# A change to a kernel

A Trainium2 kernel in raw Bass. Each change is traced through the code before it is run; then its result is given, and at the end why.

## The inputs

The reference program's inputs, by name, type and shape:

~~~text
x: float32 [1250, 1024]
src: int32 [20000]
dst: int32 [20000]
L0_gnn_W: float32 [4, 1024, 256]
L0_gnn_a_l: float32 [4, 256]
L0_gnn_a_r: float32 [4, 256]
L0_ffn_rail_maker: float32 [4, 64, 16, 16]
L0_ffn_rail_up_proj: float32 [4, 64, 64, 16]
L0_ffn_w_cproj: float32 [1024, 16384]
L1_gnn_W: float32 [1024, 1024]
L1_gnn_b: float32 [1024]
L1_ffn_w1s: float32 [1024, 256]
L1_ffn_w2s: float32 [1024, 256]
L1_ffn_w3s: float32 [256, 1024]
L1_ffn_W1: float32 [8, 1024, 256]
L1_ffn_W2: float32 [8, 1024, 256]
L1_ffn_W3: float32 [8, 256, 1024]
L1_ffn_Wg: float32 [1024, 8]
~~~

## The kernel

This version passes the check below. Parts that the changes do not touch are left out, as marked.

~~~python
from contextlib import ExitStack
import concourse.bass as bass
from concourse import mybir
F32 = mybir.dt.float32
F32R = mybir.dt.float32r
F16 = mybir.dt.float16
I32 = mybir.dt.int32
U16 = mybir.dt.uint16
ALU = mybir.AluOpType
ACT = mybir.ActivationFunctionType
AX = mybir.AxisListType
NODES = 1250
# ... lines 13 to 15 left out
P = 125
TILES = NODES // P
# ... lines 18 to 22 left out
BANK = 512
# ... lines 24 to 26 left out
PAIRS = RAILS // 2
EXPERTS = 8
INTER = 256
SLOT = 128
SLOTS = (NODES - EXPERTS) // SLOT + EXPERTS
# ... lines 32 to 69 left out
def opening(nc, ident, room, counts, ct, cnt, deg, indeg, X_all, x, w, a_l, a_r, z_d, el, er, src, dst, maker, up, combs, scales, spare, eps):
# ... lines 71 to 73 left out
    with ExitStack() as ctx:
# ... lines 75 to 87 left out
        begin, before = c.sb("begin", [TILES, 1], F32), c.sb("before", [TILES, TILES], F32)
# ... lines 89 to 116 left out
        ps_t = c.ps("ps_t", [128, 3, BANK])
# ... lines 118 to 130 left out
        x_turned, xt_set, z_sum, z_set = c.sem("x_turned"), c.sem("xt_set"), c.sem("z_sum"), c.sem("z_set")
# ... lines 132 to 139 left out
        with nc.Block() as block:
            @block.sync
            def _(sp):
# ... lines 143 to 147 left out
                sp.dma_start(up_c, up.rearrange("(o r) j h k -> (r j) o (h k)", r=8)).then_inc(weights_in, 16)
# ... lines 149 to 168 left out
            def _(pool):
                nc.gpsimd.memset(ident[:], 0.0).then_inc(ident_zero, 1)
                pool.wait_ge(ident_zero, 1)
                nc.gpsimd.affine_select(out=ident[:], in_=ident[:], compare_op=ALU.not_equal, fill=1.0, base=0,
# ... lines 173 to 196 left out
            def _(dve):
# ... lines 198 to 275 left out
                def comb_scales():
# ... lines 277 to 284 left out
                    nc.vector.tensor_scalar(scales["gelu"][:], two[:].bitcast(F32), 2.0 ** -COMB_UP / XN_UP, None, ALU.mult)
# ... lines 286 to 343 left out
            def _(pe):
                def turn(t):
                    pe.wait_ge(xn_set, t + 1)
                    if t >= 1:
                        pe.wait_ge(tu_ready, t)
                    for k in range(KT):
                        mm = nc.tensor.transpose(ps_t[:, k // 4, (k % 4) * 128:(k % 4) * 128 + P], xn[:, k * 128:(k + 1) * 128],
                                                 ident[0:P, 0:P])
                    mm.then_inc(x_turned, 1)
                def combine():
                    pe.wait_ge(spread_set, 2)
                    for o in range(OCTETS):
                        if o >= 3:
                            pe.wait_ge(comb_set, o - 2)
                        for h in range(HEADS):
                            mm = nc.tensor.matmul(ps_t[:, o % 3, h * 128:(h + 1) * 128],
# ... lines 360 to 374 left out
                nc.tensor.transpose(ps_z[0:2 * GROUPS, 0, 0:P], ends[:], ident[0:P, 0:P]).then_inc(ends_turned, 1)
                pe.wait_ge(ends_set, 1)
                nc.tensor.transpose(ps_z[0:TILES, 1, 0:2 * GROUPS], ends_col[:, 0:1].broadcast_to((2 * GROUPS, TILES)),
                                    ident[0:2 * GROUPS, 0:2 * GROUPS]).then_inc(ends_out, 1)
# ... lines 379 to 382 left out
                for t in range(TILES):
# ... lines 384 to 398 left out
                    if t == 0:
                        combine()
                        pe.wait_ge(comb_set, OCTETS)
                        turn(0)
                    pe.wait_ge(xt_set, t + 1)
                    half_z(t, 0)
                    pe.wait_ge(f_ready, t + 1)
                    for j in range(TILES):
                        mm = nc.tensor.transpose(ps_t[0:P, j // 4, (j % 4) * P:(j % 4 + 1) * P],
                                                 count_f[:, j * P:(j + 1) * P], ident[0:P, 0:P])
                    mm.then_inc(turned, 1)
                    half_z(t, 1)
                    if t + 1 < TILES:
                        turn(t + 1)
            @block.scalar
            def _(act):
# ... lines 415 to 417 left out
                def x_copy(t):
# ... lines 419 to 421 left out
                    for h in range(2):
                        cp = nc.scalar.copy(xt[t % 2][:, 4 * h:4 * h + 4, :],
                                            ps_t[:, h, :].rearrange("p (k f) -> p k f", f=128)[:, :, 0:P])
                    cp.then_inc(xt_set, 1)
                def z_copy(t, half):
# ... lines 427 to 430 left out
                    nc.scalar.copy(z[:, half * BANK:(half + 1) * BANK], ps_z[:, half, :]).then_inc(z_set, 1)
# ... lines 432 to 443 left out
                for t in range(TILES):
# ... lines 445 to 449 left out
                    if t == 0:
                        for o in range(OCTETS):
                            act.wait_ge(comb_sum, o + 1)
                            nc.scalar.copy(comb[:, o, :], ps_t[:, o % 3, :]).then_inc(comb_set, 1)
# ... lines 454 to 462 left out
                    for a, b in ((0, 4), (4, 8), (8, TILES)):
                        cp = nc.scalar.copy(ct[:, a:b, t * P:(t + 1) * P], ps_t[0:P, a // 4, 0:(b - a) * P]
# ... lines 465 to 473 left out
def attention(nc, X, ident, ct, cnt, z_d, el, er, deg, dis, stat_parts, spare, mean_var, std, rstd, eps):
# ... lines 475 to 480 left out
    with ExitStack() as ctx:
# ... lines 482 to 493 left out
        with ExitStack() as inner:
# ... lines 495 to 498 left out
            with nc.Block() as block:
# ... lines 500 to 532 left out
                def _(act):
                    def take_rows(n, row, h):
                        act.wait_ge(rows_turned, n + 1)
                        for a, w in ((0, 4), (4, 4), (8, TILES - 8)):
                            cp = nc.scalar.copy(row[:, h, a * P:(a + w) * P], ps_row[n % 2][0:P, a // 4, 0:w * P])
# ... lines 538 to 554 left out
                def _(pe):
                    def spread(n, col, h):
                        if n >= 2:
                            pe.wait_ge(rows_set, n - 1)
                        for t in range(TILES):
                            mm = nc.tensor.transpose(ps_row[n % 2][:, t // 4, (t % 4) * P:(t % 4 + 1) * P],
                                                     col[:, t, h:h + 1].broadcast_to((P, 128)), ident[0:P, 0:P])
# ... lines 562 to 577 left out
        def bank(g, d):
            return (g * HALF_T + d) % BANKS
        with nc.Block() as block:
            @block.vector
            def _(dve):
# ... lines 583 to 596 left out
                def take(g):
                    h, half = g // 2, g % 2
                    dve.wait_ge(used, (g + 1) * TILES)
                    a = bank(g, 0)
# ... lines 601 to 611 left out
                    for d in range(HALF_T):
                        b = bank(g, d)
# ... lines 614 to 667 left out
            def _(pe):
                pe.wait_ge(ones_set, 1)
                for m, (h, half, s) in enumerate(body):
# ... lines 671 to 674 left out
                    for d in range(HALF_T):
# ... lines 676 to 678 left out
                        mm = nc.tensor.matmul(ps_o[:, bank(g, d), 0:ZW], wt[m % DEEP][:, d * P:(d + 1) * P],
                                              zh[:, h, s, :], start=(s == 0), stop=(s == TILES - 1))
                    mm.then_inc(used, 1)
def rails(nc, X, mean_var, rstd, ident, combs, scales, cproj, stat_parts, w_land, row, next_scales, w_next, bias, std, eps, rooms, xt_d):
# ... lines 683 to 687 left out
    UNITS = PAIRS // 2
# ... lines 689 to 696 left out
    PARTS = ((0, 0, 2), (2, 4, 5), (0, 2, 4))
    TOP = {"b12": 0, "b11": 1, "b22": 2, "b21": 3}
    END = UNITS - 1
# ... lines 700 to 703 left out
    A_TURN = (0, 1, 0, 1, 2, 3, 2, 3)
    W_TURN = (0, 1, 2, 3, 2, 3, 4, 5)
    with ExitStack() as ctx:
# ... lines 707 to 770 left out
        with nc.Block() as block:
            @block.sync
            def _(sp):
# ... lines 774 to 817 left out
                def body(u, left):
# ... lines 819 to 832 left out
                    if left == 1:
                        sp.wait_ge(xs_in[0], 128 * UNITS - 64)
                        sp.wait_ge(xs_in[1], 128 * UNITS)
# ... lines 836 to 873 left out
            def _(act):
                def x_hi(t):
# ... lines 876 to 878 left out
                    nc.scalar.copy(by_four(stage[t % STAGES]["hi"]), turned(t)).then_inc(xt_hi_set, 1)
# ... lines 880 to 888 left out
                def gelu(name, j, before, room, junk_of):
                    bank, lo, hi = PARTS[j]
                    act.wait_ge(h_sum, before + j + 1)
                    if j == 0 and room is not None:
                        act.wait_ge(a_lo_set, room)
                    if j == 0 and junk_of is not None:
                        act.wait_ge(summed, junk_of)
                    if hi - lo == 2:
                        source = ps[:, 5 + bank:7 + bank, 0:2 * W].rearrange("p a (h f) -> p a h f", h=2)
                        to = raw[name][:, :, lo * P:hi * P].rearrange("p (a h) f -> p a h f", a=2)
                    else:
                        source = ps[:, 5 + bank, 0:HEADS * P].rearrange("p (h f) -> p h f", h=HEADS)
                        to = raw[name][:, :, lo * P:hi * P]
                    nc.scalar.activation(to, source, ACT.Gelu, scale=scales["gelu"][:, 0:1]).then_inc(gelu_set[name], 1)
# ... lines 903 to 926 left out
                def end_a_hi(p):
                    n, turn = 7 * END + p, 7 * END + A_TURN[p]
# ... lines 929 to 959 left out
                gelu("a11", 0, 0, None, None)
                gelu("a11", 1, 0, None, None)
                x_hi(TILES - 1)
                a_hi(0, 0, 0, 0)
                gelu("a11", 2, 0, None, None)
                a_hi(0, 0, 0, 1)
                w_hi(0, 1, 0)
                for j in range(3):
                    gelu("a21", j, 3, None, None)
                def body(u, b, left):
                    for q in range(7):
                        if q < 6:
                            a_hi(u, q + 1, b, 0)
                            a_hi(u, q + 1, b, 1)
                            if isinstance(u, int) and u == 0 and q == 0:
                                for j in range(3):
                                    gelu("a22", j, 6, None, None)
# ... lines 977 to 987 left out
                        if q == 1:
                            for j in range(3):
                                gelu("a12", j, 12 * u + 9, 14 * u + 2, 4 * u + 4)
                        if q == 2:
                            w_sum("b12", u + 1, "a21", 14 * u + 8)
                        if q == 4:
                            for j in range(3):
                                gelu("a21", j, 12 * u + 12, 14 * u + 8, 4 * u + 5)
                            w_sum("b11", u + 1, "a22", 14 * u + 12)
                        if q == 5:
                            for j in range(3):
                                gelu("a11", j, 12 * u + 15, 14 * u + 14, None)
                            w_sum("b22", u + 1, "a22", 14 * u + 12)
                        if q == 6:
                            for j in range(3):
                                gelu("a22", j, 12 * u + 18, 14 * u + 12, 4 * u + 7)
# ... lines 1004 to 1008 left out
                for j in range(3):
                    gelu("a12", j, 12 * END + 9, 14 * END + 2, 4 * END + 4)
# ... lines 1011 to 1019 left out
            def _(dve):
# ... lines 1021 to 1061 left out
                def end_a_lo(p):
                    part, turn = hid[(p + 1) % 2], 7 * END + A_TURN[p]
                    for piece in range(2):
                        dve.wait_ge(a_hi_set, 2 * turn + piece + 1)
# ... lines 1066 to 1293 left out
            def _(pe):
                pe.sem_inc(acc_sum, 10)
                def turn(t):
                    pe.wait_ge(xn_set, t + 1)
                    if t == 4:
                        pe.wait_ge(xt_lo_set, 1)
                    if t >= HALF_T:
                        pe.wait_ge(xt_lo_set, max(HALF_T, t - 1))
                    for k in range(KT):
                        mm = nc.tensor.transpose(ps[:, turn_bank(t) + k // 4, (k % 4) * P:(k % 4 + 1) * P],
                                                 xn[t % 2][:, k * 128:(k + 1) * 128], ident[0:P, 0:P])
                    mm.then_inc(xt_turned, 1)
                def hidden(name, j, before, turns):
                    pair, half = BLOCK[name]
                    bank, lo, hi = PARTS[j]
# ... lines 1309 to 1313 left out
                    for h in range(HEADS):
                        at = 5 + bank + (h // 2 if hi - lo == 2 else 0)
# ... lines 1316 to 1347 left out
                for t in range(TILES - 1):
                    turn(t)
# ... lines 1350 to 1352 left out
                turn(TILES - 1)
# ... lines 1354 to 1396 left out
def graph_layer(nc, X, mean_var, rstd, ident, w_part, row, scales, counts, dis, indeg, combs, stat_parts, std, eps, own_w1g, own_w2, Wg, w1s, w2s):
# ... lines 1398 to 1400 left out
    with ExitStack() as ctx:
# ... lines 1402 to 1440 left out
        with nc.Block() as block:
            @block.sync
            def _(sp):
# ... lines 1444 to 1448 left out
                sp.dma_start(own_w1g[:, :, INTER:INTER + EXPERTS], Wg.rearrange("(k p) f -> p k f", p=128)).then_inc(shared_in, 16)
                sp.dma_start(own_w1g[:, :, 0:INTER], w1s.rearrange("(k p) f -> p k f", p=128)).then_inc(shared_in, 16)
# ... lines 1451 to 1470 left out
            def _(act):
                def x_hi(t):
# ... lines 1473 to 1475 left out
                    for a in range(2):
                        cp_ = nc.scalar.copy(xt[t % 2]["hi"][:, 4 * a:4 * a + 4, :], ps_x[a][:, :, 0:P])
                    cp_.then_inc(xt_hi_set, 1)
                def count_hi(j):
# ... lines 1480 to 1482 left out
                    nc.scalar.copy(cp[j % RING][:], cnt[j % RING][:]).then_inc(c_hi_set, 1)
                def big_high():
                    act.wait_ge(big_set, 1)
                    nc.scalar.copy(big_hi[:], big[:]).then_inc(big_hi_set, 1)
                def pick_copy(half):
                    act.wait_ge(picked, half + 1)
                    nc.scalar.copy(h_pick[:, half, :], ps_x[half][0:PICKS].rearrange("p a f -> p (a f)")).then_inc(h_pick_set, 1)
# ... lines 1490 to 1515 left out
            def _(dve):
# ... lines 1517 to 1574 left out
                nc.vector.tensor_copy(own[:], ident[0:P, 0:P]).then_inc(own_set, 1)
# ... lines 1576 to 1631 left out
            def _(pe):
                def turn(t):
                    pe.wait_ge(xn_set, t + 1)
                    if t >= 1:
                        pe.wait_ge(xt_lo_set, t)
                    for k in range(KT):
                        mm = nc.tensor.transpose(ps_x[k // 4][:, k % 4, 0:P], xn[t % 2][:, k * 128:(k + 1) * 128],
                                                 ident[0:P, 0:P])
                    mm.then_inc(turned, 1)
                turn(0)
                for t in range(TILES):
                    pe.wait_ge(xt_lo_set, t + 1)
                    if t + 1 < TILES:
                        turn(t + 1)
# ... lines 1646 to 1687 left out
                    nc.tensor.matmul(ps_z[(TILES + j) % 3][:, half * BANK:(half + 1) * BANK], big_lo[:, j * P:(j + 1) * P],
                                     h_pick[:, half, :], start=False, stop=True).then_inc(summed, 1)
                for j in range(TILES):
                    pe.wait_ge(c_hi_set, j + 1)
                    aggregate(j, 0)
                    if j == 0:
                        pick_out(0)
                        aggregate(0, 1)
                        pick_out(1)
                        pe.wait_ge(big_lo_set, 1)
                        add_low(0, 0)
                        continue
                    if j == 1:
                        add_low(0, 1)
                    add_low(j, 0)
                    aggregate(j, 1)
                    add_low(j, 1)
def experts(nc, X, mean_var, rstd, ident, own_w1g, own_w2, w3s, W1, W2, W3, xn_d, out):
    TE = [P, TILES, EXPERTS]
    RING = 3
    XN = 3
    with ExitStack() as ctx:
        c = Core(nc, ctx, "ffn")
        logits = c.sb("logits", TE, F32)
        tokens, slot_expert = c.sb("tokens", [SLOT, SLOTS], I32), c.sb("slot_expert", [1, SLOTS], I32)
        xn = [c.sb(f"xn{k}", [P, DIM], F32) for k in range(XN)]
        xt = [c.sb(f"xt{k}", [128, KT, SLOT], F32) for k in range(2)]
        own_w3 = c.sb("own_w3", [128, 2, DIM], F32)
        w12 = [c.sb(f"w12_{k}", [128, KT, 2 * INTER], F32) for k in range(RING)]
        w3 = [c.sb(f"w3_{k}", [128, 2, DIM], F32) for k in range(RING)]
        gelu_f = [c.sb(f"gelu{k}", [SLOT, INTER], F32) for k in range(2)]
        gate_f = [c.sb(f"gate{k}", [SLOT, INTER], F32) for k in range(2)]
        own_gt = c.sb("own_gt", [128, TILES, 2, P], F32)
        gt = [c.sb(f"gt{k}", [128, 2, SLOT], F32) for k in range(2)]
        xg = [c.sb(f"xg{k}", [SLOT, DIM], F32) for k in range(2)]
        res = [c.sb(f"res{k}", [SLOT, DIM], F32) for k in range(2)]
        best, best_key = c.sb("best", [P, TILES], F32), c.sb("best_key", [P, TILES], F32)
        rank_i, rank = c.sb("rank_i", TE, I32), c.sb("rank", TE, F32)
        is_best, key, hot = c.sb("is_best", TE, F32), c.sb("key", TE, F32), c.sb("hot", TE, F32)
        upper, ones = c.sb("upper", [P, P], F32), c.sb("ones", [P, P], F32)
        cum = c.sb("cum", [P, TILES + 1, EXPERTS], F32)
        level_i, level = c.sb("level_i", [P, EXPERTS, TILES], I32), c.sb("level", [P, EXPERTS, TILES], F32)
        above = c.sb("above", [P, EXPERTS, TILES], F32)
        slots, upto, base = [c.sb(n, [P, EXPERTS], F32) for n in ("slots", "upto", "base")]
        order_i, order = c.sb("order_i", [P, EXPERTS, EXPERTS], I32), c.sb("order", [P, EXPERTS, EXPERTS], F32)
        counted = c.sb("counted", [P, EXPERTS, EXPERTS], F32)
        place1, place2, place3 = c.sb("place1", TE, F32), c.sb("place2", TE, F32), c.sb("place3", TE, F32)
        pos, pos_i = c.sb("pos", [P, TILES], F32), c.sb("pos_i", [P, TILES], I32)
        slot_i, slot = c.sb("slot_i", [1, SLOTS, EXPERTS], I32), c.sb("slot", [1, SLOTS, EXPERTS], F32)
        past = c.sb("past", [1, SLOTS, EXPERTS], F32)
        of_slot = c.sb("of_slot", [1, SLOTS], F32)
        node_i, node1 = c.sb("node_i", [P, TILES], I32), c.sb("node1", [P, TILES], F32)
        lane_i, lane = c.sb("lane_i", [P, SLOT], I32), c.sb("lane", [P, SLOT], F32)
        first_i, first = c.sb("first_i", [P, SLOTS], I32), c.sb("first", [P, SLOTS], F32)
        low_i, high_i = c.sb("low_i", [P, TILES], I32), c.sb("high_i", [P, TILES], I32)
        low, high = c.sb("low", [P, TILES], F32), c.sb("high", [P, TILES], F32)
        in_lane, in_slot = c.sb("in_lane", [P, TILES, SLOT], F32), c.sb("in_slot", [P, TILES, SLOTS], F32)
        put = c.sb("put", [P, TILES, SLOTS], F32)
        nobody, token_f = c.sb("nobody", [SLOT, SLOTS], F32), c.sb("token_f", [SLOT, SLOTS], F32)
# ... lines 1747 to 1752 stand in the diff
        xn_set, xn_stored = c.sem("xn_set"), [c.sem(f"xn_stored{k}") for k in range(XN)]
        turned, xt_set, up_sum = c.sem("turned"), c.sem("xt_set"), c.sem("up_sum")
        gelu_set, logits_set, gate_set = c.sem("gelu_set"), c.sem("logits_set"), c.sem("gate_set")
        g_turned, gt_set, y_sum, y_taken = c.sem("g_turned"), c.sem("gt_set"), c.sem("y_sum"), c.sem("y_taken")
        xs_stored = [c.sem(f"xs_stored{k}") for k in range(TILES)]
        blank, xg_in = c.sem("blank"), [c.sem(f"xg_in{k}") for k in range(2)]
        out_stored = [c.sem(f"out_stored{k}") for k in range(2)]
        made, upper_set, step, hot_set, ranked = [c.sem(n) for n in ("made", "upper_set", "step", "hot_set", "ranked")]
        put_set, slot_set = c.sem("put_set"), c.sem("slot_set")
        placed, tokens_set = c.sem("placed"), c.sem("tokens_set")
        UNITS = TILES + SLOTS
        with nc.Block() as block:
            @block.sync
            def _(sp):
                sp.dma_start(own_w3[:], w3s.rearrange("(k p) f -> p k f", p=128)).then_inc(own_in, 16)
                for t in range(TILES):
                    sp.wait_ge(xn_set, t + 1)
                    rows_to(sp, xn_d[t * P:(t + 1) * P, :], xn[t % XN][:], xn_stored[t % XN])
                sp.wait_ge(slot_set, 1)
                sources = [w.rearrange("e (k p) f -> e p k f", p=128) for w in (W1, W2, W3)]
                def load(s):
                    r = s % RING
                    which = sp.value_load(slot_expert[0:1, s:s + 1], min_val=0, max_val=EXPERTS - 1)
                    if s >= RING:
                        sp.wait_ge(up_sum, TILES + s - RING + 1)
                    sp.dma_start(w12[r][:, :, 0:INTER], sources[0][which]).then_inc(up_in[r], 16)
                    sp.dma_start(w12[r][:, :, INTER:2 * INTER], sources[1][which]).then_inc(up_in[r], 16)
                    if s >= RING:
                        sp.wait_ge(y_sum, 2 * (TILES + s - RING) + 2)
                    sp.dma_start(w3[r][:], sources[2][which]).then_inc(down_in[r], 16)
                for s in range(SLOTS):
                    load(s)
            @block.gpsimd
            def _(pool):
                nc.gpsimd.iota(rank_i[:], [[0, TILES], [-1, EXPERTS]], base=EXPERTS, channel_multiplier=0).then_inc(made, 1)
                nc.gpsimd.iota(level_i[:], [[0, EXPERTS], [SLOT, TILES]], base=0, channel_multiplier=0).then_inc(made, 1)
                nc.gpsimd.iota(order_i[:], [[-1, EXPERTS], [1, EXPERTS]], base=0, channel_multiplier=0).then_inc(made, 1)
                nc.gpsimd.iota(slot_i[:], [[1, SLOTS], [0, EXPERTS]], base=0, channel_multiplier=0).then_inc(made, 1)
                nc.gpsimd.iota(node_i[:], [[P, TILES]], base=1, channel_multiplier=1).then_inc(made, 1)
                nc.gpsimd.iota(lane_i[:], [[1, SLOT]], base=0, channel_multiplier=0).then_inc(made, 1)
                nc.gpsimd.iota(first_i[:], [[SLOT, SLOTS]], base=0, channel_multiplier=0).then_inc(made, 1)
                nc.gpsimd.memset(ones[:], 1.0).then_inc(made, 1)
                pool.wait_ge(made, 8)
                nc.gpsimd.affine_select(out=upper[:], in_=ones[:], compare_op=ALU.is_gt, fill=0.0, base=0,
                                        pattern=[[1, P]], channel_multiplier=-1).then_inc(upper_set, 1)
                for b in range(2):
                    nc.gpsimd.memset(xg[b][:], 0.0).then_inc(blank, 1)
                pool.wait_ge(blank, 2)
                for k in range(XN):
                    pool.wait_ge(xn_stored[k], 32 * ((TILES - 1 - k) // XN + 1))
                pool.wait_ge(tokens_set, 1)
                def gather(s):
                    if s >= 2:
                        pool.wait_ge(turned, 2 * (TILES + s - 2) + 2)
                    nc.gpsimd.indirect_dma_start(out=xg[s % 2][:], out_offset=None, in_=xn_d,
                                                 in_offset=bass.IndirectOffsetOnAxis(ap=tokens[:, s:s + 1], axis=0),
                                                 bounds_check=NODES - 1, oob_is_err=False).then_inc(xg_in[s % 2], 16)
                def scatter(s):
                    pool.wait_ge(y_taken, 2 * (TILES + s) + 2)
                    nc.gpsimd.indirect_dma_start(out=out, out_offset=bass.IndirectOffsetOnAxis(ap=tokens[:, s:s + 1], axis=0),
                                                 in_=res[s % 2][:], in_offset=None, bounds_check=NODES - 1,
                                                 oob_is_err=False, compute_op=ALU.add).then_inc(out_stored[s % 2], 16)
                gather(0)
                gather(1)
                for t in range(TILES):
                    pool.wait_ge(xs_stored[t], 32)
                gather(2)
                for s in range(SLOTS):
                    if s + 3 < SLOTS:
                        gather(s + 3)
                    scatter(s)
                for b in range(2):
                    pool.wait_ge(out_stored[b], 16 * ((SLOTS - 1 - b) // 2 + 1))
            @block.scalar
            def _(act):
                def x_copy(u):
                    n = P if u < TILES else SLOT
                    for h in range(2):
                        act.wait_ge(turned, 2 * u + h + 1)
                        if u >= 2:
                            act.wait_ge(up_sum, u - 1)
                        nc.scalar.copy(xt[u % 2][:, 4 * h:4 * h + 4, 0:n], ps_t[h][:, :, 0:n]).then_inc(xt_set, 1)
                def gelu(u):
                    n = P if u < TILES else SLOT
                    act.wait_ge(up_sum, u + 1)
                    if u >= 2:
                        act.wait_ge(gate_set, u - 1)
                    nc.scalar.activation(gelu_f[u % 2][0:n, :], ps_a[u % 2][0:n, 0:INTER], ACT.Gelu).then_inc(gelu_set, 1)
# ... lines 1841 to 1859 stand in the diff
                for t in range(TILES):
                    store(t)
                x_copy(TILES)
                gelu(TILES)
                x_copy(TILES + 1)
                for u in range(TILES, UNITS):
                    g_copy(u)
                    if u + 1 < UNITS:
                        gelu(u + 1)
                    if u + 2 < UNITS:
                        x_copy(u + 2)
            @block.vector
            def _(dve):
                n = [0]
                def chain(ins):
                    n[0] += 1
                    ins.then_inc(step, 1)
                    dve.wait_ge(step, n[0])
                def bc(a, shape, axis):
                    return a.unsqueeze(axis).broadcast_to(shape)
                def normalise(t):
                    if t >= XN:
                        dve.wait_ge(turned, 2 * (t - XN) + 2)
                        dve.wait_ge(xn_stored[t % XN], 32 * (t // XN))
                    nc.vector.tensor_scalar(xn[t % XN][:], X[:, t, :], mean_var[:, t, 0:1], rstd[:, t:t + 1],
                                            ALU.subtract, ALU.mult).then_inc(xn_set, 1)
                def gate(u):
                    m = P if u < TILES else SLOT
                    dve.wait_ge(gelu_set, u + 1)
                    if u < TILES:
                        nc.vector.tensor_copy(logits[:, u, :], ps_a[u % 2][0:P, INTER:INTER + EXPERTS]).then_inc(logits_set, 1)
                    if u >= 2:
                        dve.wait_ge(g_turned, u - 1)
                    nc.vector.tensor_tensor(gate_f[u % 2][0:m, :], gelu_f[u % 2][0:m, :], ps_b[u % 2][0:m, 0:INTER],
                                            ALU.mult).then_inc(gate_set, 1)
                def own_out(t):
                    for h in range(2):
                        cols = slice(h * BANK, (h + 1) * BANK)
                        dve.wait_ge(y_sum, 2 * t + h + 1)
                        nc.vector.tensor_tensor(X[:, t, cols], ps_y[0:P, h, :], X[:, t, cols], ALU.add).then_inc(y_taken, 1)
                def slot_out(s):
                    u = TILES + s
                    if s >= 2:
                        dve.wait_ge(out_stored[s % 2], 16 * ((s - 2) // 2 + 1))
                    for h in range(2):
                        cols = slice(h * BANK, (h + 1) * BANK)
                        dve.wait_ge(y_sum, 2 * u + h + 1)
                        nc.vector.tensor_copy(res[s % 2][:, cols], ps_y[:, h, :]).then_inc(y_taken, 1)
                normalise(0)
                normalise(1)
                normalise(2)
                dve.wait_ge(made, 8)
                for a, b in ((rank, rank_i), (level, level_i), (order, order_i), (node1, node_i), (lane, lane_i), (first, first_i)):
                    nc.vector.tensor_copy(a[:], b[:])
                nc.vector.tensor_copy(slot[:], slot_i[:])
                chain(nc.vector.memset(cum[:, 0, :], 0.0))
                for u in range(TILES):
                    gate(u)
                    if u + 3 < TILES:
                        normalise(u + 3)
                dve.wait_ge(logits_set, TILES)
                chain(nc.vector.tensor_reduce(best[:], logits[:], AX.X, ALU.max))
                chain(nc.vector.tensor_tensor(is_best[:], logits[:], bc(best[:], TE, 2), ALU.is_equal))
                chain(nc.vector.tensor_tensor(key[:], is_best[:], rank[:], ALU.mult))
                chain(nc.vector.tensor_reduce(best_key[:], key[:], AX.X, ALU.max))
                nc.vector.tensor_tensor(hot[:], key[:], bc(best_key[:], TE, 2), ALU.is_equal).then_inc(hot_set, 1)
                own_out(0)
                dve.wait_ge(ranked, 1)
                all_of = ps_b[0][0:P, 0:TILES * EXPERTS].rearrange("p (t e) -> p t e", e=EXPERTS)
                rank_of = ps_a[0][0:P, 0:TILES * EXPERTS].rearrange("p (t e) -> p t e", e=EXPERTS)
                for t in range(TILES):
                    chain(nc.vector.tensor_tensor(cum[:, t + 1, :], cum[:, t, :], all_of[:, t, :], ALU.add))
                chain(nc.vector.tensor_tensor(above[:], level[:], bc(cum[:, TILES, :], [P, EXPERTS, TILES], 2), ALU.is_lt))
                chain(nc.vector.tensor_reduce(slots[:], above[:], AX.X, ALU.add))
                chain(nc.vector.scalar_tensor_tensor(counted[:], order[:], 0.0, bc(slots[:], [P, EXPERTS, EXPERTS], 1),
                                                     ALU.is_le, ALU.mult))
                chain(nc.vector.tensor_reduce(upto[:], counted[:], AX.X, ALU.add))
                chain(nc.vector.tensor_tensor(past[:], slot[:], bc(upto[0:1, :], [1, SLOTS, EXPERTS], 1), ALU.is_ge))
                chain(nc.vector.tensor_reduce(of_slot[:], past[:], AX.X, ALU.add))
                nc.vector.tensor_scalar(slot_expert[:], of_slot[:], float(EXPERTS - 1), None, ALU.min).then_inc(slot_set, 1)
                own_out(1)
                chain(nc.vector.tensor_tensor(base[:], upto[:], slots[:], ALU.subtract))
                chain(nc.vector.tensor_tensor(place1[:], cum[:, 0:TILES, :], rank_of, ALU.add))
                chain(nc.vector.scalar_tensor_tensor(place2[:], bc(base[:], TE, 1), float(SLOT), place1[:], ALU.mult, ALU.add))
                chain(nc.vector.tensor_tensor(place3[:], place2[:], hot[:], ALU.mult))
                chain(nc.vector.tensor_reduce(pos[:], place3[:], AX.X, ALU.add))
                chain(nc.vector.tensor_copy(pos_i[:], pos[:]))
                nc.vector.tensor_scalar(low_i[:], pos_i[:], SLOT - 1, None, ALU.bitwise_and)
                chain(nc.vector.tensor_scalar(high_i[:], pos_i[:], 4096 - SLOT, None, ALU.bitwise_and))
                nc.vector.tensor_copy(high[:], high_i[:])
                chain(nc.vector.tensor_copy(low[:], low_i[:]))
                chain(nc.vector.tensor_tensor(in_slot[:], bc(first[:], [P, TILES, SLOTS], 1), bc(high[:], [P, TILES, SLOTS], 2),
                                              ALU.is_equal))
                nc.vector.tensor_tensor(put[:], in_slot[:], bc(node1[:], [P, TILES, SLOTS], 2), ALU.mult)
                nc.vector.tensor_tensor(in_lane[:], bc(lane[:], [P, TILES, SLOT], 1), bc(low[:], [P, TILES, SLOT], 2),
                                        ALU.is_equal).then_inc(put_set, 1)
                own_out(2)
                dve.wait_ge(placed, 1)
                chain(nc.vector.tensor_scalar(nobody[:], ps_a[1][:, 0:SLOTS], 0.0, float(2 * NODES), ALU.is_equal, ALU.mult))
                chain(nc.vector.scalar_tensor_tensor(token_f[:], ps_a[1][:, 0:SLOTS], -1.0, nobody[:], ALU.add, ALU.add))
                nc.vector.tensor_copy(tokens[:], token_f[:]).then_inc(tokens_set, 1)
                for t in range(3, TILES):
                    own_out(t)
                gate(TILES)
                for s in range(SLOTS):
                    if s + 1 < SLOTS:
                        gate(TILES + s + 1)
# ... lines 1967 to 1973 stand in the diff
                    else:
# ... lines 1975 to 1982 stand in the diff
                        for k in range(4):
                            mm = nc.tensor.transpose(ps_t[h][:, k, 0:m], x[0:m, (4 * h + k) * 128:(4 * h + k + 1) * 128],
                                                     ident[0:m, 0:m])
                        mm.then_inc(turned, 1)
                def up(u):
                    b = u % 2
                    if u >= 2:
                        pe.wait_ge(gate_set, u - 1)
                    if u < TILES:
                        m = P
                        wa, wb = own_w1g, own_w2
                    else:
                        m, s = SLOT, u - TILES
                        pe.wait_ge(up_in[s % RING], 32 * (s // RING + 1))
                        wa, wb = w12[s % RING][:, :, 0:INTER], w12[s % RING][:, :, INTER:2 * INTER]
                    na = INTER + EXPERTS if u < TILES else INTER
                    for k in range(KT):
                        pe.wait_ge(xt_set, 2 * u + k // 4 + 1)
                        nc.tensor.matmul(ps_a[b][0:m, 0:na], xt[b][:, k, 0:m], wa[:, k, :], start=(k == 0), stop=(k == KT - 1))
# ... lines 2002 to 2015 stand in the diff
                    pe.wait_ge(gt_set, u + 1)
                    if u < TILES:
                        g, w = own_gt[:, u], own_w3
                        if u == 0:
                            pe.wait_ge(own_in, 16)
                    else:
                        s = u - TILES
                        g, w = gt[u % 2], w3[s % RING]
                        pe.wait_ge(down_in[s % RING], 16 * (s // RING + 1))
                    for h in range(2):
                        if u >= 1:
                            pe.wait_ge(y_taken, 2 * (u - 1) + h + 1)
                        for k in range(2):
# ... lines 2029 to 2043 stand in the diff
                nc.tensor.matmul(ps_a[0][0:P, 0:TILES * EXPERTS], upper[:], flat, start=True, stop=True)
                nc.tensor.matmul(ps_b[0][0:P, 0:TILES * EXPERTS], ones[:], flat, start=True, stop=True).then_inc(ranked, 1)
                down(1)
                down(2)
                pe.wait_ge(put_set, 1)
                for t in range(TILES):
                    mm = nc.tensor.matmul(ps_a[1][:, 0:SLOTS], in_lane[:, t, :], put[:, t, :], start=(t == 0), stop=(t == TILES - 1))
# ... lines 2051 to 2065 stand in the diff
    def scratch(name, shape, dt=F32):
        return nc.dram_tensor(name, shape, dt, kind="Internal").ap()
    counts = scratch("counts", (NODES, NODES), U16)
    z_d = scratch("z_d", (NODES, DIM))
    xn_d = scratch("xn_d", (NODES, DIM))
    xt_d = scratch("xt_d", (2, 128, TILES, RAILS // 8 * P), F16)
    with ExitStack() as ctx:
        keep = Core(nc, ctx, "keep")
        X_all = keep.sb("X", [128, TILES, DIM], F32)
        X = X_all[0:P]
        ident = keep.sb("ident", [128, 128], F32)
        mean_var, rstd = keep.sb("mean_var", [P, TILES, 2], F32), keep.sb("rstd", [P, TILES], F32)
        el, er = keep.sb("el", [P, TILES, HEADS], F32), keep.sb("er", [P, TILES, HEADS], F32)
        dis = keep.sb("dis", [P, TILES], F32)
        stat_parts = keep.sb("stat_parts", [P, TILES, 2, 6], F32)
        scales = {n: keep.sb(f"scale_{n}", [128, 1], F32) for n in ("gelu", "hidden", "out")}
        deg, indeg = keep.sb("deg", [P, TILES], F32), keep.sb("indeg", [P, TILES], F32)
        std, eps = keep.sb("std", [P, TILES], F32), keep.sb("eps", [P, 1], F32)
        spare = [keep.sb("own_w1g", [128, KT * (INTER + EXPERTS)], F32), keep.sb("own_w2", [128, KT * INTER], F32)]
        own_w1g, own_w2 = [room[:].rearrange("p (k f) -> p k f", k=KT) for room in spare]
        early = ctx.enter_context(ExitStack())
        c = Core(nc, early, "early")
        combs = {n: c.sb(f"comb_{n}", [128, RAILS // 8, HEADS, 128], F16) for n in ("hi", "lo")}
        with ExitStack() as counting:
            c = Core(nc, counting, "counts")
            room = c.sb("room", [128, 2 * TILES * NODES], U16)
            ct, cnt = [room[0:P, k * TILES * NODES:(k + 1) * TILES * NODES].rearrange("p (t d) -> p t d", t=TILES) for k in range(2)]
            opening(nc, ident, room, counts, ct, cnt, deg, indeg, X_all, x, W0, a_l, a_r, z_d, el, er, src, dst, maker, up, combs, scales, spare, eps)
            attention(nc, X, ident, ct, cnt, z_d, el, er, deg, dis, stat_parts, spare, mean_var, std, rstd, eps)
        recycle(nc)
        c = Core(nc, early, "carried")
        w_land = [c.sb(f"w_land{k}", [128, HEADS, DIM], F32) for k in range(2)]
        w_part = {n: w_land[k][:].rearrange("p k d -> p (k d)").bitcast(F16).rearrange("p (k d) -> p k d", k=KT)
                  for k, n in enumerate(("hi", "lo"))}
        row = c.sb("row", [128, DIM], F32)
        next_scales = {n: c.sb(n, [128, 1], I32 if n.endswith("up") else F32) for n in ("w_up", "w_down", "h_up", "h_down")}
        rails(nc, X, mean_var, rstd, ident, combs, scales, cproj, stat_parts, w_land, row, next_scales, W1g, b1g, std, eps, spare, xt_d)
        graph_layer(nc, X, mean_var, rstd, ident, w_part, row, next_scales, counts, dis, indeg, combs, stat_parts, std, eps, own_w1g, own_w2, Wg, w1s, w2s)
        early.close()
        recycle(nc)
        experts(nc, X, mean_var, rstd, ident, own_w1g, own_w2, w3s, W1, W2, W3, xn_d, out)
def kernel(x, src, dst, L0_gnn_W, L0_gnn_a_l, L0_gnn_a_r, L0_ffn_rail_maker, L0_ffn_rail_up_proj, L0_ffn_w_cproj,
           L1_gnn_W, L1_gnn_b, L1_ffn_w1s, L1_ffn_w2s, L1_ffn_w3s, L1_ffn_W1, L1_ffn_W2, L1_ffn_W3, L1_ffn_Wg):
    import numpy as np
    import concourse.bacc as bacc
    from concourse.bass_utils import run_bass_kernel_spmd
    laid = {
        "x": np.asarray(x),
        "src": np.asarray(src).reshape(CHUNKS, P).T,
        "dst": np.asarray(dst).reshape(CHUNKS, P).T,
        "W0": np.asarray(L0_gnn_W).transpose(1, 0, 2).reshape(DIM, DIM),
        "a_l": np.asarray(L0_gnn_a_l).reshape(DIM),
        "a_r": np.asarray(L0_gnn_a_r).reshape(DIM),
        "maker": np.asarray(L0_ffn_rail_maker).transpose(1, 3, 0, 2),
        "up": np.asarray(L0_ffn_rail_up_proj).transpose(1, 3, 0, 2),
        "cproj": np.asarray(L0_ffn_w_cproj).T,
        "W1g": np.asarray(L1_gnn_W).T,
        "b1g": np.asarray(L1_gnn_b),
        "w1s": np.asarray(L1_ffn_w1s), "w2s": np.asarray(L1_ffn_w2s), "w3s": np.asarray(L1_ffn_w3s),
# ... lines 2125 to 2135 left out
~~~

## The check

Each version is built for the chip and then run in the instruction-level simulator with its race detector on. The run must end, and the outputs must be finite and agree with the reference within bounds. A version can fail by a data race, a semaphore race, a deadlock, NaN or inf, wrong values, a read of memory that it has not written, or a refusal by the build. The simulator fills memory that was never written with NaN and refuses most reads of bytes that still belong to an earlier tile.

## Change 1, to the kernel above

~~~diff
--- before.py
+++ after.py
@@ -1747,6 +1747,7 @@
         ps_t = [c.ps(f"ps_t{k}", [128, 4, 128]) for k in range(2)]
         ps_a = [c.ps(f"ps_a{k}", [SLOT, BANK]) for k in range(2)]
         ps_b = [c.ps(f"ps_b{k}", [SLOT, BANK]) for k in range(2)]
+        ps_g = [bank[:, INTER:2 * INTER].rearrange("p (k f) -> p k f", f=128) for bank in ps_b]
         ps_y = c.ps("ps_y", [SLOT, 2, BANK])
         own_in = c.sem("own_in")
         up_in, down_in = [c.sem(f"up_in{k}") for k in range(RING)], [c.sem(f"down_in{k}") for k in range(RING)]
@@ -1841,19 +1842,19 @@
                 def g_copy(u):
                     act.wait_ge(g_turned, u + 1)
                     if u < TILES:
-                        nc.scalar.copy(own_gt[:, u], ps_t[0][:, 0:2, 0:P]).then_inc(gt_set, 1)
+                        nc.scalar.copy(own_gt[:, u], ps_g[u % 2][:, :, 0:P]).then_inc(gt_set, 1)
                     else:
                         if u >= TILES + 2:
                             act.wait_ge(y_sum, 2 * (u - 2) + 2)
-                        nc.scalar.copy(gt[u % 2][:], ps_t[0][:, 0:2, :]).then_inc(gt_set, 1)
+                        nc.scalar.copy(gt[u % 2][:], ps_g[u % 2]).then_inc(gt_set, 1)
                 def store(t):
                     act.wait_ge(y_taken, 2 * t + 2)
                     rows_to(act, out[t * P:(t + 1) * P, :], X[:, t, :], xs_stored[t])
                 x_copy(0)
                 for u in range(TILES):
+                    gelu(u)
                     if u + 1 < TILES:
                         x_copy(u + 1)
-                    gelu(u)
                     if u >= 1:
                         g_copy(u - 1)
                 g_copy(TILES - 1)
@@ -1967,7 +1968,7 @@
                     slot_out(s)
             @block.tensor
             def _(pe):
-                def turn(u, g_done):
+                def turn(u):
                     if u < TILES:
                         pe.wait_ge(xn_set, u + 1)
                         x, m = xn[u % XN], P
@@ -1975,8 +1976,6 @@
                         s = u - TILES
                         pe.wait_ge(xg_in[s % 2], 16 * (s // 2 + 1))
                         x, m = xg[s % 2], SLOT
-                    if g_done:
-                        pe.wait_ge(gt_set, g_done)
                     for h in range(2):
                         if u >= 1:
                             pe.wait_ge(xt_set, 2 * (u - 1) + h + 1)
@@ -2002,14 +2001,14 @@
                         mm = nc.tensor.matmul(ps_b[b][0:m, 0:INTER], xt[b][:, k, 0:m], wb[:, k, :], start=(k == 0),
                                               stop=(k == KT - 1))
                     mm.then_inc(up_sum, 1)
-                def gate_turn(u, x_done):
+                def gate_turn(u):
                     m = P if u < TILES else SLOT
                     pe.wait_ge(gate_set, u + 1)
-                    pe.wait_ge(xt_set, x_done)
-                    if u >= 1:
-                        pe.wait_ge(gt_set, u)
+                    if u >= 2:
+                        pe.wait_ge(gt_set, u - 1)
                     for k in range(2):
-                        mm = nc.tensor.transpose(ps_t[0][:, k, 0:m], gate_f[u % 2][0:m, k * 128:(k + 1) * 128], ident[0:m, 0:m])
+                        mm = nc.tensor.transpose(ps_g[u % 2][:, k, 0:m], gate_f[u % 2][0:m, k * 128:(k + 1) * 128],
+                                                 ident[0:m, 0:m])
                     mm.then_inc(g_turned, 1)
                 def down(u):
                     m = P if u < TILES else SLOT
@@ -2029,15 +2028,15 @@
                             mm = nc.tensor.matmul(ps_y[0:m, h, :], g[:, k, :], w[:, k, h * BANK:(h + 1) * BANK], start=(k == 0),
                                                   stop=(k == 1))
                         mm.then_inc(y_sum, 1)
-                turn(0, 0)
+                turn(0)
                 for u in range(TILES):
+                    up(u)
                     if u + 1 < TILES:
-                        turn(u + 1, max(u - 1, 0))
-                    up(u)
+                        turn(u + 1)
                     if u >= 1:
-                        gate_turn(u - 1, 2 * min(u + 2, TILES))
+                        gate_turn(u - 1)
                 down(0)
-                gate_turn(TILES - 1, 2 * TILES)
+                gate_turn(TILES - 1)
                 pe.wait_ge(hot_set, 1)
                 pe.wait_ge(upper_set, 1)
                 flat = hot[:].rearrange("p t e -> p (t e)")
@@ -2051,15 +2050,15 @@
                 mm.then_inc(placed, 1)
                 for t in range(3, TILES):
                     down(t)
-                turn(TILES, TILES)
+                turn(TILES)
                 up(TILES)
-                turn(TILES + 1, TILES)
+                turn(TILES + 1)
                 for u in range(TILES, UNITS):
-                    gate_turn(u, 2 * min(u + 2, UNITS))
+                    gate_turn(u)
                     if u + 1 < UNITS:
                         up(u + 1)
                     if u + 2 < UNITS:
-                        turn(u + 2, u + 1)
+                        turn(u + 2)
                     down(u)
 def program(nc, out, x, src, dst, W0, a_l, a_r, maker, up, cproj, W1g, b1g, w1s, w2s, w3s, W1, W2, W3, Wg):
     Core.spent.clear()
~~~

### Trace

1. The hunks in diff order.
   - `ps_g` is new: columns 256 to 511 of each `ps_b` bank, viewed as [128, 2, 128].
   - `g_copy` (ACT) reads `ps_g[u % 2]` instead of `ps_t[0]`.
   - The ACT own loop now runs `gelu(u)`, `x_copy(u + 1)`, `g_copy(u - 1)`.
   - `turn` loses `g_done` and its wait on `gt_set`.
   - `gate_turn` loses its `xt_set` wait, waits `gt_set >= u - 1` from u = 2 instead of `>= u` from u = 1, and writes `ps_g[u % 2]`.
   - The PE own loop runs `up(u)`, `turn(u + 1)`, `gate_turn(u - 1)`. The calls in the slot phase only lose arguments.

2. Shape and legality of `ps_g`. `ps_b[k]` is [128, 512] fp32, which is 2048 bytes per partition and one full bank. The view holds 2 × 128 columns starting at byte 1024. TensorE writes it as fp32 and ACT reads it, and both may access PSUM. `own_gt[:, u]` is [128, 2, 125] against `ps_g[..][:, :, 0:P]`, also [128, 2, 125]. For slots both sides are [128, 2, 128]. The operands are legal, and no space is added.

3. Are the bytes written before they are read? `gate_turn(u)` writes k = 0 and 1 with columns 0:m, then increments `g_turned`. `g_copy(u)` waits `g_turned >= u + 1` and reads m columns. Every byte read has been written.

4. Removed waits around `ps_t`. The old `gt_set` wait in `turn` and the old `xt_set` wait in `gate_turn` protected `ps_t[0]`, which both used. Now only `turn` writes `ps_t` and only `x_copy` reads it. `pe.wait_ge(xt_set, 2 * (u - 1) + h + 1)` covers bank h for each u >= 1. That removal is closed.

5. Reuse of `ps_g` itself. `gate_turn(u)` overwrites what `g_copy(u - 2)` reads. The wait `gt_set >= u - 1` means g_copies 0 to u - 2 are done. For u = 2 the value is 1, so `g_copy(0)` is done; for u = 10 it is 9, so `g_copy(8)` is done. Closed.

6. `gate_turn(u)` against the DVE read of the same bank. `gate(u)` reads `ps_b[u % 2][.., 0:INTER]` and increments `gate_set`; `gate_turn(u)` waits `gate_set >= u + 1`. The next DVE read of that bank, `gate(u + 2)`, follows `up(u + 2)` through `up_sum` and `gelu_set`. Ordered.

7. Accumulation bits. `up` uses start at k = 0, which clears bits across the whole bank but leaves data. On PE, `gate_turn(u)` stands between the complete groups `up(u)` and `up(u + 2)`. No accumulation in that bank is open at the transposes, and data in columns 256 to 511 survives the start flag. Values are not damaged by the flags.

8. Can `up(u + 2)` write bank `ps_b[u % 2]` while `g_copy(u)` reads columns 256 to 511 of it? Take u = 0.
   - PE issues `up(0)`, `turn(1)`, `up(1)`, `turn(2)`, `gate_turn(0)`, `up(2)`.
   - `up(2)` waits `gate_set >= 1`, which `gate_turn(0)` already required, and `xt_set >= 5` for k = 0 to 3, then 6 for k = 4 to 7.
   - ACT runs `x_copy(0)`, `gelu(0)`, `x_copy(1)`, `gelu(1)`, `x_copy(2)`, `g_copy(0)`.
   - `xt_set` reaches 5 and 6 in `x_copy(2)`, the instructions directly before `g_copy(0)` on ACT.
   - None of those values follows `g_copy(0)`. Its own signal is `gt_set >= 1`, and `up` never waits on `gt_set`.
   - No other PE wait supplies it: `gate_turn(0)` has no `gt_set` wait, and `gate_turn(1)` comes after `up(2)`, itself with none.

9. Does timing keep them apart anyway? Once `x_copy(2)` finishes half 1, PE is released for the k = 4 to 7 matmuls into `ps_a[0]` and `ps_b[0]`, while ACT goes straight to `g_copy(0)`, which reads `ps_b[0]`. The two start from the same event and tend to run side by side. The bytes differ, 0 to 255 against 256 to 511, but the bank and the partitions are the same. The Trainium skill's PSUM page states that a TensorE write and a ScalarE read in one bank and quadrant collide even at disjoint columns, that the hardware does not arbitrate, and that readers mostly get wrong data.

10. A middle and a last trip of the own loop. For u = 4, `up(6)` needs `gate_set >= 5` and `xt_set >= 13` and 14; `gate_turn(4)` gave `gt_set >= 3`, so only copies 0 to 2 are known done. `g_copy(4)`, after `x_copy(6)`, is unordered with `up(6)`. For u = 7, `up(9)` against `g_copy(7)` has the same gap.

11. The ranking matmul. `ps_b[0][0:P, 0:80]` is written after `gate_turn(9)`, which guarantees `gt_set >= 8`, so `g_copy(7)`. `g_copy(8)` reads `ps_b[0]` and is not covered by `down(0)` (`gt_set >= 1`) or `hot_set`. It is a second gap, though the DVE chain before `hot_set` probably leaves time.

12. Slot phase. PE runs `gate_turn(u)`, `up(u + 1)`, `turn(u + 2)`, `down(u)`. `down(u)` waits `gt_set >= u + 1` before `up(u + 2)`, so reuse is ordered there.

13. Deadlock? In the first trips `up(0)` needs `x_copy(0)`; `gelu(0)` needs `up(0)`; `x_copy(1)` needs `turn(1)`, which follows `up(0)`. `gate_turn(0)` needs `gate(0)` on DVE, which needs `gelu(0)`; `g_copy(0)` needs `gate_turn(0)`. `up(2)` needs `x_copy(2)`, which stands ahead of `g_copy(0)`. In slots, `gate_turn(10)` needs `gate(10)` after `gelu(10)`, and `x_copy(11)` follows `turn(11)`. There is no cycle. Each semaphore keeps its single incrementing engine.

14. Weighing. Shapes, written bytes, reuse of `ps_g` and progress all hold. The finding is `up(u + 2)` on PE against `g_copy(u)` on ACT in one `ps_b` bank, already at u = 0, with nothing ordering them and near-simultaneous release. The gap before the ranking matmul comes later and is less likely to overlap. The forecast is a PSUM bank conflict, reported as a data race.

Verdict before the run: it fails with a data race (chance of passing: 9 in 100).

### Result

The version failed with a data race.

~~~text
PsumBankConflict: PSUM bank conflict (core 0): PE WRITE(ffn_ps_b0) and the earlier Activation READ(ffn_ps_b0) both use PSUM bank 4, partitions 0-31, and nothing orders them: the earlier instruction is Activation instruction #982 and engine PE is only synchronized with Activation instructions through #980.
Prior Instruction I-13378 : ACT TensorCopy wait:S[ffn_g_turned]>=1 out=[dt.float32@ffn_own_gt_set:[[2500, 128], [1, 250]]] in=[dt.float32@ffn_ps_b0_set+256:[[512, 128], [128, 2], [1, 125]]]  update:S[ffn_gt_set]++1
Current Instruction I-14102 :  PE Matmult out=[dt.float32@ffn_ps_b0_set:[[512, 125], [1, 256]]] in=[dt.float32@keep_own_w2_set:[[2048, 128], [1, 256]], dt.float32@ffn_xt0_set:[[1024, 128], [1, 125]]] start_tensor_calc=True stop_tensor_calc=False tile_size=(128, 128) tile_position=(0, 0) 
~~~

## Trying a fix

Step 8 found it. Activation #982 waits `ffn_g_turned` >= 1, so it is `g_copy(0)`; PE's `start` matmul with `keep_own_w2` and `ffn_xt0` opens `up(2)`. Through #980 PE knows only `x_copy(2)` half 0. Both use bank 4. Step 11 names the same slip before the ranking matmul.

~~~diff
--- before.py
+++ after.py
@@ -1988,4 +1988,5 @@
                     if u >= 2:
                         pe.wait_ge(gate_set, u - 1)
+                        pe.wait_ge(gt_set, u - 1)
                     if u < TILES:
                         m = P
@@ -2041,4 +2042,5 @@
                 pe.wait_ge(upper_set, 1)
                 flat = hot[:].rearrange("p t e -> p (t e)")
+                pe.wait_ge(gt_set, TILES - 1)
                 nc.tensor.matmul(ps_a[0][0:P, 0:TILES * EXPERTS], upper[:], flat, start=True, stop=True)
                 nc.tensor.matmul(ps_b[0][0:P, 0:TILES * EXPERTS], ones[:], flat, start=True, stop=True).then_inc(ranked, 1)
~~~

`up(u)` now follows `g_copy(u - 2)`, and the ranking matmul follows `g_copy(8)`, the last own copy from `ps_b[0]`. No cycle arises: `gate_turn(u - 2)` precedes `up(u)` on PE, and on ACT `g_copy(u - 2)` stands before `gelu(u)`, behind only `x_copy(u)` and `gelu(u - 1)`, whose PE work is already issued. In the slots `down(u - 2)` already waited for that count. The remaining risk is a second conflict hidden behind the first; none appears in the printed order. Chance of passing: 92 in 100.

The patched version passed the check.

The pass confirms that no reported conflict remains; on a chip the patched version was not run. The patch cures the fault and keeps `ps_g`, giving up the overlap of `up(u)` with `g_copy(u - 2)`. No run tested the ranking wait alone, so its need rests on the code. Not quite true is "opens `up(2)`": a matmul into `ps_a[0]` at k = 0 precedes the reported one.

## Why change 1 failed

What decides is a PSUM rule by bank and partitions, not by bytes. The message applies it, and the Trainium skill's PSUM page gives it: TensorE writing while ScalarE reads one bank and quadrant raises an error, and colliding reads mostly return wrong data. On a chip the copy into `own_gt` would likely be wrong; not run there. Before the change `g_copy` read `ps_t[0]`, so `up` shared no bank with it.

The trace in hindsight. The forecast was right. Step 8 decided it: it ran both queues and found no `gt_set` wait ahead of `up(2)`. Three side remarks are false, though none changes a conclusion. Step 10 says that only copies 0 to 2 are known done before `up(6)`, but `up(6)` also waits `xt_set >= 13`, and the first half of `x_copy(6)` follows `g_copy(3)` on ACT, so copy 3 is done too; `g_copy(4)` stays unordered. Step 6 calls `gate(u + 2)` the next DVE read of the bank, but for u = 8 it is the read of `all_of`, ordered through `ranked`. Step 9 dwelt on the k = 4 to 7 matmuls, while the reported write is the start matmul, released one half copy earlier; the gap is the same. Step 9 also calls 0 to 255 and 256 to 511 bytes; they are fp32 columns, and the second range starts at byte 1024.

The second fault, step 11, recounts correctly, but no run showed it: the failing run stopped before the ranking matmul, and the patched version already closes that gap with `pe.wait_ge(gt_set, TILES - 1)`, a count of 9.

To carry over. When a result moves into the unused columns of a PSUM bank that another engine's matmuls refill, check that every write of that bank and quadrant by the other engine is ordered before or after the new read, by a direct wait or through a chain of waits, since disjoint columns do not separate two engines.
